# A change to a kernel

A Trainium2 kernel in raw Bass for eight cores. Each change is traced through the code before it is run; then its result is given, and at the end why.

## The inputs

The reference program's inputs, by name, type and shape, before any split over the cores:

~~~text
x: float32 [64, 64, 112, 112]
L0_conv_weight: float32 [64, 64]
L0_conv_bias: float32 [64]
L0_conv_offsets: int32 [64, 2]
L1_conv_weights: float32 [64, 8]
~~~

## The kernel

This version passes the check below.

~~~python
from contextlib import ExitStack
import concourse.bass as bass
from concourse import mybir
import numpy as np
CORES = 8
P = 128
C = 64
BATCH, H, W = 64, 112, 112
IMAGES = BATCH // CORES
HALVES = P // C
HALF_ROWS = H // HALVES
HALF = HALF_ROWS * W
IMAGE = C * H * W
SHARE = IMAGES * IMAGE
NORM_GROUPS = 32
MEMBERS = P // NORM_GROUPS
PAD = 3
HALO = -(-(PAD * W + PAD) // 64) * 64
BANK = 512
PIECE = 4 * W
PIECES = HALF // PIECE
GROUP_PIECES = 2
GROUP = GROUP_PIECES * PIECE
GROUPS = HALF // GROUP
CHUNK_GROUPS = ((0, 2), (2, 4), (4, 6), (6, 7))
CHUNKS = len(CHUNK_GROUPS)
IMAGE_BUFS = 5
SHIFT_BUFS = 2
SLOTS = 3
LAYER1_AFTER = [(0,) * GROUPS, (0, 0, 0, 0, 2, 1, 1)] + [(0, 0, 1, 2, 2, 1, 1)] * (IMAGES - 3) \
    + [(0, 0, 1, 0, 0, 2, 0)]
STATS_PIECES = [(0, 0, 0, 1, 2, 2, 2), (2, 4, 1, 2, 5, 0, 0)] + [(1, 0, 2, 5, 6, 0, 0)] * (IMAGES - 3) + [(0,) * GROUPS]
PIECES_BETWEEN = (1, 2)
LAYER1_BETWEEN = 2
LAST_STATS_AFTER, LAST_ROOT_AFTER = 2, 3
EPS = 1e-5
assert HALF % GROUP == 0 and PIECE <= BANK and all(sum(pieces) == PIECES for pieces in STATS_PIECES[1:-1])
assert IMAGES * IMAGE + 2 * HALO < 1 << 24
TAPS = 8
TAP_STRIDE = TAPS // 2
TAP_COLUMNS = P + (TAPS - 1) * HALVES
IDENTITY, SAME_GROUP, FIRST_TAP = 0, P, 2 * P
PARITY = FIRST_TAP + TAP_COLUMNS
ROW_LIMIT = PARITY + HALVES
SIGNS = ROW_LIMIT + HALVES
W0_ROW = SIGNS + MEMBERS - 1
W1_ROW = W0_ROW + C
BIAS = W1_ROW + TAPS
PARAMETERS = BIAS + 1
def chunk_of(g):
    return next(j for j, (first, end) in enumerate(CHUNK_GROUPS) if first <= g < end)
def chunk_span(j):
    first, end = CHUNK_GROUPS[j]
    return slice(first * GROUP, end * GROUP)
def build(nc, x, offsets, parameters, out):
    f32, i32 = mybir.dt.float32, mybir.dt.int32
    ALU, ACT, AX = mybir.AluOpType, mybir.ActivationFunctionType, mybir.AxisListType.X
    x_images = x[HALO:HALO + SHARE].rearrange("(n p f) -> n p f", n=IMAGES, p=P)
    x_elements = x.rearrange("(n o) -> n o", o=1)
    out_images = out.rearrange("b c h w -> (b c h w)").rearrange("(n p f) -> n p f", n=IMAGES, p=P)
    with ExitStack() as ctx:
        def sb(name, shape, dt=f32):
            return ctx.enter_context(nc.sbuf_tensor(name, shape, dt))
        def sem(name):
            return ctx.enter_context(nc.semaphore(name))
        images = [sb(f"images{b}", [P, HALF]) for b in range(IMAGE_BUFS)]
        shifted = [sb(f"shifted{s}", [P, HALF]) for s in range(SHIFT_BUFS)]
        square_out = sb("square_out", [P, GROUP])
        params = sb("params", [P, PARAMETERS])
        group_mean = sb("group_mean", [P, P])
        group_share = sb("group_share", [P, P])
        w0_blocks = sb("w0_blocks", [P, P])
        w1_diagonals = sb("w1_diagonals", [P, TAPS, P])
        w1_blocks = sb("w1_blocks", [P, P])
        w0_scaled = sb("w0_scaled", [P, 2, P])
        w1_scaled = sb("w1_scaled", [P, 2, P])
        bias0 = sb("bias0", [P, 2, 1])
        bias1 = sb("bias1", [P, 2, 1])
        shift_guess = sb("shift_guess", [P, 2, 1])
        group_bias = sb("group_bias", [P, 1])
        bn = sb("bn", [P, PIECES, 6])
        moments = sb("moments", [P, MEMBERS + 1])
        x1_sums = sb("x1_sums", [P, 2, 2, GROUPS])
        x1_totals = sb("x1_totals", [P, 2])
        x_stats_g = sb("x_stats_g", [P, 2, MEMBERS + 1])
        x1_stats_g = sb("x1_stats_g", [P, 2])
        small = sb("small", [P, 2, 6])
        offs = sb("offs", [P, 2], i32)
        offs_f = sb("offs_f", [P, 2])
        flat_shift = sb("flat_shift", [P, 2])
        start = sb("start", [P, GROUPS], i32)
        index = sb("index", [P, IMAGES, GROUPS], i32)
        col_mask = sb("col_mask", [P, 2, PAD], i32)
        row_mask = sb("row_mask", [P, 2, PAD], i32)
        slots = [ctx.enter_context(nc.psum_tensor(f"slot{s}", [P, GROUP_PIECES, BANK], f32)) for s in range(SLOTS)]
        stats_ps = ctx.enter_context(nc.psum_tensor("stats_ps", [P, BANK], f32))
        mean_ps = ctx.enter_context(nc.psum_tensor("mean_ps", [P, BANK], f32))
        params_loaded, offsets_loaded = sem("params_loaded"), sem("offsets_loaded")
        matrices_ready, w1_spread, w1_placed = sem("matrices_ready"), sem("w1_spread"), sem("w1_placed")
        w1_taken = sem("w1_taken")
        starts_ready, index_ready = sem("starts_ready"), sem("index_ready")
        x_loaded = [[sem(f"x_loaded{b}_{j}") for j in range(CHUNKS)] for b in range(IMAGE_BUFS)]
        stored = [[sem(f"stored{b}_{j}") for j in range(CHUNKS)] for b in range(IMAGE_BUFS)]
        gathered = [[sem(f"gathered{s}_{j}") for j in range(CHUNKS)] for s in range(SHIFT_BUFS)]
        edges_fixed = sem("edges_fixed")
        l0_filled, l1_filled = sem("l0_filled"), sem("l1_filled")
        l0_added, l1_evacuated = sem("l0_added"), sem("l1_evacuated")
        squares_summed = sem("squares_summed")
        moments_ready, stats_ready = sem("moments_ready"), sem("stats_ready")
        variance_ready, root_ready = sem("variance_ready"), sem("root_ready")
        weights_ready, mean_ready, bias_ready = sem("weights_ready"), sem("mean_ready"), sem("bias_ready")
        masks_ready = sem("masks_ready")
        dve_step = sem("dve_step")
        identity = params[:, IDENTITY:IDENTITY + P]
        same_group = params[:, SAME_GROUP:SAME_GROUP + P]
        def column(at):
            return params[:, at:at + 1]
        bias_in = column(BIAS)
        def image(n):
            return images[n % IMAGE_BUFS]
        def image_uses(n):
            return n // IMAGE_BUFS + 1
        def shift_buf(n):
            return shifted[n % SHIFT_BUFS]
        def group(t, g):
            return t[:, g * GROUP:(g + 1) * GROUP].rearrange("p (b c) -> p b c", b=GROUP_PIECES)
        def products_in(slot):
            return slots[slot][:, :, 0:PIECE]
        chains = [("x", 0), ("x1", 0), ("x", 1)]
        for n in range(2, IMAGES):
            chains += [("x", n), ("x1", n - 1)]
        chains.append(("x1", IMAGES - 1))
        def x_chain(n):
            return chains.index(("x", n))
        def x1_chain(n):
            return chains.index(("x1", n))
        TOTAL = IMAGES * GROUPS
        following = {}
        order, done = [], 0
        for n in range(IMAGES):
            for g in range(GROUPS):
                count = LAYER1_AFTER[n][g]
                following[n, g] = range(done, done + count)
                order += [(0, n * GROUPS + g)] + [(1, t) for t in following[n, g]]
                done += count
            if n == 0:
                between = range(LAYER1_BETWEEN)
                order += [(1, t) for t in between]
                done = LAYER1_BETWEEN
        rest = range(done, TOTAL)
        order += [(1, t) for t in rest]
        place = {item: k for k, item in enumerate(order)}
        def slot_of(layer, t):
            return place[layer, t] % SLOTS
        block = ctx.enter_context(nc.Block())
        @block.sync
        def _(sp):
            def load(n):
                for j in range(CHUNKS):
                    if n >= IMAGE_BUFS:
                        sp.wait_ge(stored[n % IMAGE_BUFS][j], 16 * image_uses(n - IMAGE_BUFS))
                    sp.dma_start(image(n)[:, chunk_span(j)], x_images[n, :, chunk_span(j)]) \
                        .then_inc(x_loaded[n % IMAGE_BUFS][j], 16)
            def store(n):
                for j, (first, end) in enumerate(CHUNK_GROUPS):
                    sp.wait_ge(l1_evacuated, n * GROUPS + end)
                    sp.dma_start(out_images[n, :, chunk_span(j)], image(n)[:, chunk_span(j)]) \
                        .then_inc(stored[n % IMAGE_BUFS][j], 16)
            sp.dma_start(offs[:], offsets[:, :]).then_inc(offsets_loaded, 16)
            sp.dma_start(params[:], parameters[:, :]).then_inc(params_loaded, 16)
            for n in range(IMAGES):
                if n > 0:
                    sp.wait_ge(gathered[(n - 1) % SHIFT_BUFS][0], 16 * ((n - 1) // SHIFT_BUFS + 1))
                load(n)
                if n + 1 >= IMAGE_BUFS and n + 1 < IMAGES:
                    store(n + 1 - IMAGE_BUFS)
            sp.wait_ge(gathered[(IMAGES - 1) % SHIFT_BUFS][CHUNKS // 2 - 1], 16 * ((IMAGES - 1) // SHIFT_BUFS + 1))
            for n in range(IMAGES - IMAGE_BUFS, IMAGES):
                store(n)
            for b in range(IMAGE_BUFS):
                for j in range(CHUNKS):
                    sp.wait_ge(stored[b][j], 16 * len(range(b, IMAGES, IMAGE_BUFS)))
        @block.gpsimd
        def _(pool):
            nc.gpsimd.iota(start[:], [[GROUP, GROUPS]], base=HALO, channel_multiplier=HALF).then_inc(starts_ready, 1)
            pool.wait_ge(params_loaded, 16)
            for j in range(TAPS):
                nc.gpsimd.tensor_scalar(w1_diagonals[:, j, :], identity, column(W1_ROW + j), None, ALU.mult) \
                    .then_inc(w1_spread, 1)
            for n in range(IMAGES):
                pool.wait_ge(index_ready, n + 1)
                if n > 0:
                    pool.wait_ge(x_loaded[n % IMAGE_BUFS][0], 16 * image_uses(n))
                for j, (first, end) in enumerate(CHUNK_GROUPS):
                    if n >= SHIFT_BUFS:
                        pool.wait_ge(l0_filled, (n - SHIFT_BUFS) * GROUPS + end)
                    nc.gpsimd.indirect_dma_start(
                        shift_buf(n)[:, chunk_span(j)], None, x_elements,
                        bass.IndirectOffsetOnAxis(ap=index[:, n, first:first + 1], axis=0)) \
                        .then_inc(gathered[n % SHIFT_BUFS][j], 16)
        @block.scalar
        def _(act):
            def square(n, g):
                t = n * GROUPS + g
                act.wait_ge(l0_added, t + 1)
                if t > 0:
                    act.wait_ge(squares_summed, t)
                nc.scalar.activation(group(square_out, 0), group(image(n), g), ACT.Square,
                                     bias=shift_guess[:, n % 2, :],
                                     accum_out=x1_sums[:, n % 2, 1, g:g + 1]).then_inc(squares_summed, 1)
            def layer1(t):
                n, g = divmod(t, GROUPS)
                if g == 0:
                    act.wait_ge(bias_ready, x1_chain(n) + 1)
                act.wait_ge(l1_filled, t + 1)
                nc.scalar.activation(group(image(n), g), products_in(slot_of(1, t)), ACT.Identity,
                                     bias=bias1[:, n % 2, :]).then_inc(l1_evacuated, 1)
            def root(number, layer):
                act.wait_ge(variance_ready, number + 1)
                nc.scalar.activation(small[:, layer, 2:3], small[:, layer, 1:2], ACT.Sqrt).then_inc(root_ready, 1)
            act.wait_ge(w1_placed, 1)
            nc.scalar.activation(w1_blocks[:], mean_ps[:, 0:P], ACT.Identity).then_inc(w1_taken, 1)
            root(0, 0)
            for n in range(IMAGES):
                for g in range(GROUPS):
                    if g == 2 and n > 1:
                        root(x1_chain(n - 1), 1)
                    if g == GROUPS - 1 and 0 < n < IMAGES - 1:
                        root(x_chain(n + 1), 0)
                    if g > 0:
                        square(n, g - 1)
                    elif n > 1:
                        square(n - 1, GROUPS - 1)
                    for t in following[n, g]:
                        layer1(t)
                if n == 0:
                    square(0, GROUPS - 1)
                    root(x1_chain(0), 1)
                    for t in between:
                        if t == 0:
                            root(x_chain(1), 0)
                        layer1(t)
            square(IMAGES - 1, GROUPS - 1)
            for t in rest:
                if t == rest[0] + LAST_ROOT_AFTER:
                    root(x1_chain(IMAGES - 1), 1)
                layer1(t)
        @block.vector
        def _(dve):
            steps = 0
            def then(ins):
                nonlocal steps
                steps += 1
                ins.then_inc(dve_step, 1)
                dve.wait_ge(dve_step, steps)
            V = nc.vector
            dve.wait_ge(offsets_loaded, 16)
            then(V.tensor_copy(offs_f[:], offs[:]))
            then(V.scalar_tensor_tensor(flat_shift[:, 0:1], offs_f[:, 0:1], float(W), offs_f[:, 1:2],
                                        ALU.mult, ALU.add))
            dve.wait_ge(starts_ready, 1)
            for n in range(IMAGES):
                V.tensor_scalar(index[:, n, :], start[:], flat_shift[:, 0:1], float(n * IMAGE), ALU.add, ALU.add) \
                    .then_inc(index_ready, 1)
            dve.wait_ge(params_loaded, 16)
            for k in range(PAD):
                V.tensor_scalar(row_mask[:, 0, k:k + 1], offs_f[:, 0:1], float(k), column(ROW_LIMIT),
                                ALU.add, ALU.is_lt)
                V.tensor_scalar(row_mask[:, 1, k:k + 1], offs_f[:, 0:1], float(k), column(ROW_LIMIT + 1),
                                ALU.add, ALU.is_gt)
                V.tensor_scalar(col_mask[:, 0, k:k + 1], offs_f[:, 1:2], float(k), 0.0, ALU.add, ALU.is_lt)
                last = V.tensor_scalar(col_mask[:, 1, k:k + 1], offs_f[:, 1:2], float(k), float(PAD - 1),
                                       ALU.add, ALU.is_gt)
            then(last)
            V.tensor_scalar(group_mean[:], same_group, 1 / MEMBERS, None, ALU.mult)
            V.tensor_scalar(group_share[:], same_group, 1 / (MEMBERS * HALF), None, ALU.mult).then_inc(matrices_ready, 1)
            by_half = w0_blocks[:].rearrange("p (o h) -> p h o", h=HALVES)
            for h in range(HALVES):
                ins = V.tensor_scalar(by_half[:, h, :], params[:, W0_ROW:W0_ROW + C], column(PARITY + h), None, ALU.mult)
            then(ins)
            def x_stats(n, k):
                first = k * PIECE // GROUP
                if k * PIECE == chunk_span(chunk_of(first)).start:
                    dve.wait_ge(x_loaded[n % IMAGE_BUFS][chunk_of(first)], 16 * image_uses(n))
                return V.bn_stats(bn[:, k, :], image(n)[:, k * PIECE:(k + 1) * PIECE])
            def x_moments():
                then(V.bn_aggr(moments[:, 0:2], bn[:].rearrange("p k s -> p (k s)")))
                V.tensor_scalar(moments[:, 2:MEMBERS + 1], params[:, SIGNS:SIGNS + MEMBERS - 1], moments[:, 0:1], None,
                                ALU.mult).then_inc(moments_ready, 1)
            def x_variance(n):
                s, stats = small[:, 0, :], x_stats_g[:, n % 2, :]
                dve.wait_ge(stats_ready, x_chain(n) + 1)
                then(V.tensor_copy(stats, stats_ps[:, 0:MEMBERS + 1]))
                V.scalar_tensor_tensor(shift_guess[:, n % 2, :], stats[:, 0:1], -1.0, group_bias[:],
                                       ALU.mult, ALU.subtract)
                contrasts = stats[:, 2:MEMBERS + 1]
                then(V.scalar_tensor_tensor(s[:, 3:MEMBERS + 2], contrasts, 1.0, contrasts, ALU.mult, ALU.mult,
                                            accum_out=s[:, 0:1]))
                V.tensor_scalar(s[:, 1:2], s[:, 0:1], stats[:, 1:2], EPS, ALU.add, ALU.add) \
                    .then_inc(variance_ready, 1)
            def x1_moments(n):
                dve.wait_ge(squares_summed, (n + 1) * GROUPS)
                V.reduce_sum(x1_totals[:], x1_sums[:, n % 2, :, :], AX).then_inc(moments_ready, 1)
            def x1_variance(n):
                s = small[:, 1, :]
                dve.wait_ge(stats_ready, x1_chain(n) + 1)
                then(V.tensor_copy(x1_stats_g[:], stats_ps[:, 0:2]))
                then(V.tensor_tensor(s[:, 0:1], x1_stats_g[:, 0:1], shift_guess[:, n % 2, :], ALU.add))
                then(V.scalar_tensor_tensor(s[:, 4:5], s[:, 0:1], s[:, 0:1], x1_stats_g[:, 1:2],
                                            ALU.mult, ALU.subtract))
                V.tensor_scalar(s[:, 1:2], s[:, 4:5], -1.0, EPS, ALU.mult, ALU.add).then_inc(variance_ready, 1)
            def weights(number, layer, n):
                s = small[:, layer, :]
                dve.wait_ge(root_ready, number + 1)
                then(V.reciprocal(s[:, 0:1], s[:, 2:3]))
                then(V.scalar_tensor_tensor(s[:, 3:4], s[:, 0:1], s[:, 1:2], s[:, 0:1], ALU.mult, ALU.mult))
                then(V.tensor_scalar(s[:, 4:5], s[:, 3:4], -0.5, 1.5, ALU.mult, ALU.add))
                if layer == 0:
                    V.tensor_scalar(w0_scaled[:, n % 2, :], w0_blocks[:], s[:, 0:1], s[:, 4:5], ALU.mult, ALU.mult) \
                        .then_inc(weights_ready, 1)
                else:
                    then(V.tensor_tensor(s[:, 3:4], s[:, 0:1], s[:, 4:5], ALU.mult))
                    V.scalar_tensor_tensor(w1_scaled[:, n % 2, :], w1_blocks[:], s[:, 3:4], identity,
                                           ALU.mult, ALU.add).then_inc(weights_ready, 1)
            def bias(number, layer, n):
                dve.wait_ge(mean_ready, number + 1)
                if layer == 0:
                    ins = V.tensor_tensor(bias0[:, n % 2, :], bias_in, mean_ps[:, 0:1], ALU.subtract)
                else:
                    ins = V.tensor_tensor(bias1[:, n % 2, :], x1_stats_g[:, 0:1], mean_ps[:, 0:1], ALU.subtract)
                ins.then_inc(bias_ready, 1)
                if layer == 0:
                    dve.wait_ge(bias_ready, number + 1)
            def edge(n, j):
                dve.wait_ge(gathered[n % SHIFT_BUFS][j], 16 * (n // SHIFT_BUFS + 1))
                mean = x_stats_g[:, n % 2, 0:1].unsqueeze(2)
                here = chunk_span(j)
                rows = (here.stop - here.start) // W
                for side, at in ((0, 0), (1, HALF - PAD * W)):
                    if here.start <= at < here.stop:
                        outer = shift_buf(n)[:, at:at + PAD * W].rearrange("p (h w) -> p h w", w=W)
                        then(V.copy_predicated(outer, row_mask[:, side, :].unsqueeze(2).to_broadcast([P, PAD, W]),
                                               mean.to_broadcast([P, PAD, W])))
                columns = bass.AP(tensor=shift_buf(n), offset=here.start,
                                  ap=[[HALF, P], [W, rows], [W - PAD, 2], [1, PAD]])
                V.copy_predicated(
                    columns, col_mask[:].unsqueeze(1).to_broadcast([P, rows, 2, PAD]),
                    mean.unsqueeze(3).to_broadcast([P, rows, 2, PAD])).then_inc(edges_fixed, 1)
            def layer0(n, g):
                t = n * GROUPS + g
                dve.wait_ge(l0_filled, t + 1)
                V.scalar_tensor_tensor(group(image(n), g), products_in(slot_of(0, t)), bias0[:, n % 2, :],
                                       group(image(n), g), ALU.add, ALU.add,
                                       accum_out=x1_sums[:, n % 2, 0, g:g + 1]).then_inc(l0_added, 1)
            for k in range(PIECES):
                ins = x_stats(0, k)
            then(ins)
            x_moments()
            dve.wait_ge(stats_ready, 1)
            then(V.tensor_copy(group_bias[:], stats_ps[:, MEMBERS + 1:MEMBERS + 2]))
            x_variance(0)
            weights(0, 0, 0)
            edge(0, 0)
            bias(0, 0, 0)
            def next_pieces(n, first, end):
                for k in range(first, end):
                    ins = x_stats(n, k)
                    if k == PIECES - 1:
                        then(ins)
                        x_moments()
            for n in range(IMAGES):
                has_next = n + 1 < IMAGES
                taken = 0
                for g in range(GROUPS):
                    if g == GROUPS - 1 and n > 0 and has_next:
                        x_variance(n + 1)
                        edge(n + 1, 0)
                        weights(x_chain(n + 1), 0, n + 1)
                    layer0(n, g)
                    if g + 2 < GROUPS and g + 2 == CHUNK_GROUPS[chunk_of(g + 2)][0]:
                        edge(n, chunk_of(g + 2))
                    if n > 1:
                        if g == 0:
                            x1_moments(n - 1)
                        if g == 1:
                            x1_variance(n - 1)
                        if g == 2:
                            weights(x1_chain(n - 1), 1, n - 1)
                        if g == 3:
                            bias(x1_chain(n - 1), 1, n - 1)
                    if has_next:
                        next_pieces(n + 1, taken, taken + STATS_PIECES[n][g])
                        taken += STATS_PIECES[n][g]
                        if g == GROUPS - 1 and n > 0:
                            bias(x_chain(n + 1), 0, n + 1)
                if n == 0:
                    x1_moments(0)
                    next_pieces(1, taken, taken + PIECES_BETWEEN[0])
                    taken += PIECES_BETWEEN[0]
                    x1_variance(0)
                    next_pieces(1, taken, taken + PIECES_BETWEEN[1])
                    taken += PIECES_BETWEEN[1]
                    dve.wait_ge(w1_taken, 1)
                    weights(x1_chain(0), 1, 0)
                    bias(x1_chain(0), 1, 0)
                    next_pieces(1, taken, PIECES)
                    x_variance(1)
                    edge(1, 0)
                    weights(x_chain(1), 0, 1)
                    bias(x_chain(1), 0, 1)
            x1_moments(IMAGES - 1)
            x1_variance(IMAGES - 1)
            weights(x1_chain(IMAGES - 1), 1, IMAGES - 1)
            bias(x1_chain(IMAGES - 1), 1, IMAGES - 1)
        @block.tensor
        def _(pe):
            def products(weight, source, g, slot):
                from_, into = group(source, g), products_in(slot)
                for k in range(GROUP_PIECES):
                    ins = nc.tensor.matmul(into[:, k, :], weight, from_[:, k, :], start=True, stop=True)
                return ins
            def slot_free(layer, t):
                before = place[layer, t] - SLOTS
                if before >= 0:
                    used_by, number = order[before]
                    pe.wait_ge(l1_evacuated if used_by else l0_added, number + 1)
            def layer0(n, g):
                t = n * GROUPS + g
                if g == 0:
                    pe.wait_ge(weights_ready, x_chain(n) + 1)
                if g == CHUNK_GROUPS[chunk_of(g)][0]:
                    pe.wait_ge(edges_fixed, n * CHUNKS + chunk_of(g) + 1)
                slot_free(0, t)
                products(w0_scaled[:, n % 2, :], shift_buf(n), g, slot_of(0, t)).then_inc(l0_filled, 1)
            def layer1(t):
                n, g = divmod(t, GROUPS)
                if g == 0:
                    pe.wait_ge(weights_ready, x1_chain(n) + 1)
                slot_free(1, t)
                products(w1_scaled[:, n % 2, :], image(n), g, slot_of(1, t)).then_inc(l1_filled, 1)
            def x_group_stats(number):
                pe.wait_ge(moments_ready, number + 1)
                if number > 0:
                    pe.wait_ge(bias_ready, number)
                nc.tensor.matmul(stats_ps[:, 0:MEMBERS + 1], group_mean[:], moments[:], start=True, stop=True) \
                    .then_inc(stats_ready, 1)
            def x1_group_stats(number):
                pe.wait_ge(moments_ready, number + 1)
                pe.wait_ge(bias_ready, number)
                nc.tensor.matmul(stats_ps[:, 0:2], group_share[:], x1_totals[:],
                                 start=True, stop=True).then_inc(stats_ready, 1)
            def mean_product(number, layer, n):
                pe.wait_ge(weights_ready, number + 1)
                weight, mean = ((w0_scaled[:, n % 2, :], x_stats_g[:, n % 2, 0:1]),
                                (w1_scaled[:, n % 2, :], x1_stats_g[:, 0:1]))[layer]
                nc.tensor.matmul(mean_ps[:, 0:1], weight, mean, start=True, stop=True).then_inc(mean_ready, 1)
            pe.wait_ge(matrices_ready, 1)
            pe.wait_ge(params_loaded, 16)
            nc.tensor.matmul(stats_ps[:, MEMBERS + 1:MEMBERS + 2], group_mean[:], bias_in, start=True, stop=True)
            pe.wait_ge(w1_spread, TAPS)
            for j in range(TAPS):
                at = FIRST_TAP + (TAPS - 1 - j) * HALVES
                ins = nc.tensor.matmul(mean_ps[:, 0:P], params[:, at:at + P], w1_diagonals[:, j, :],
                                       start=j == 0, stop=j == TAPS - 1)
            ins.then_inc(w1_placed, 1)
            x_group_stats(0)
            pe.wait_ge(w1_taken, 1)
            mean_product(0, 0, 0)
            for n in range(IMAGES):
                for g in range(GROUPS):
                    layer0(n, g)
                    if n > 1:
                        if g == 1:
                            x1_group_stats(x1_chain(n - 1))
                        if g == 3:
                            mean_product(x1_chain(n - 1), 1, n - 1)
                    for t in following[n, g]:
                        layer1(t)
                    if 0 < n < IMAGES - 1 and g == GROUPS - 1:
                        mean_product(x_chain(n + 1), 0, n + 1)
                    if 0 < n < IMAGES - 1 and g == GROUPS - 2:
                        x_group_stats(x_chain(n + 1))
                if n == 0:
                    x1_group_stats(x1_chain(0))
                    mean_product(x1_chain(0), 1, 0)
                    for t in between:
                        layer1(t)
                        if t == 0:
                            x_group_stats(x_chain(1))
                    mean_product(x_chain(1), 0, 1)
            last = x1_chain(IMAGES - 1)
            for t in rest:
                layer1(t)
                if t == rest[0] + LAST_STATS_AFTER:
                    x1_group_stats(last)
                if t == TOTAL - GROUPS:
                    mean_product(last, 1, IMAGES - 1)
def _constants():
    partition = np.arange(P)
    half, member = partition % HALVES, partition % MEMBERS
    same_group = np.kron(np.eye(NORM_GROUPS), np.ones((MEMBERS, MEMBERS)))
    first_tap = (partition // HALVES * TAP_STRIDE * HALVES + half)[:, None]
    taps = (np.arange(TAP_COLUMNS)[None, :] - (TAPS - 1) * HALVES - first_tap) % P == 0
    parity = np.stack([half == 0, half == 1], axis=1)
    far = 4 * H
    limits = np.stack([np.where(half == 0, 0, -far), np.where(half == 1, PAD - 1, far)], axis=1)
    signs = np.array([[1, 1, -1, -1], [1, -1, 1, -1], [1, -1, -1, 1]])[:, member].T
    return np.concatenate([np.eye(P), same_group, taps, parity, limits, signs], axis=1).astype(np.float32)
def kernel(**inputs):
    import concourse.bacc as bacc
    from concourse.bass_utils import run_bass_kernel_spmd
    nc = bacc.Bacc("TRN2", target_bir_lowering=False, num_devices=CORES)
    w0, w1, b0, offsets = (np.repeat(np.asarray(inputs[name]), HALVES, axis=0) for name in
                           ("L0_conv_weight", "L1_conv_weights", "L0_conv_bias", "L0_conv_offsets"))
    shared = {"in_offsets": offsets,
              "in_parameters": np.concatenate([_constants(), w0, w1, b0[:, None]], axis=1)}
    x = np.ascontiguousarray(inputs["x"]).reshape(-1)
    around = np.zeros(HALO, x.dtype)
    x = np.concatenate([around, x, around])
    per_core = [{"in_x": x[c * SHARE:(c + 1) * SHARE + 2 * HALO], **shared}
                for c in range(CORES)]
    args = [nc.dram_tensor(name, a.shape, mybir.dt.from_np(a.dtype), kind="ExternalInput").ap()
            for name, a in per_core[0].items()]
    out = nc.dram_tensor("out", (IMAGES, C, H, W), mybir.dt.float32, kind="ExternalOutput").ap()
    build(nc, *args, out)
    results = run_bass_kernel_spmd(nc, per_core, core_ids=list(range(CORES))).results
    return np.concatenate([r["out"] for r in results])
~~~

## The check

Each version is built for the chip and then run in the instruction-level simulator with its race detector on. The run must end, and the outputs must be finite and agree with the reference within bounds. A version can fail by a data race, a semaphore race, a deadlock, NaN or inf, wrong values, a read of memory that it has not written, or a refusal by the build. The simulator fills memory that was never written with NaN and refuses most reads of bytes that still belong to an earlier tile.

## Change 1, to the kernel above

~~~diff
--- before.py
+++ after.py
@@ -416,8 +416,11 @@
         def _(pe):
             def products(weight, source, g, slot):
                 from_, into = group(source, g), products_in(slot)
-                for k in range(GROUP_PIECES):
-                    ins = nc.tensor.matmul(into[:, k, :], weight, from_[:, k, :], start=True, stop=True)
+                first, second = slice(0, P // 2), slice(P // 2, P)
+                for rows, k, opens in ((first, 0, True), (second, 1, True), (first, 1, False), (second, 0, False)):
+                    for columns in (first, second):
+                        ins = nc.tensor.matmul(into[columns, k, :], weight[rows, columns], from_[rows, k, :],
+                                               start=opens, stop=not opens)
                 return ins
             def slot_free(layer, t):
                 before = place[layer, t] - SLOTS
~~~

### Trace

1. One hunk, inside `products` on the tensor queue.
   - `first, second = slice(0, P // 2), slice(P // 2, P)` gives partitions 0–63 and 64–127.
   - The old loop issued two K=128, M=128 matmuls, one per bank of the slot. The new loop issues eight K=64, M=64 matmuls. It touches `weight[rows, columns]`, `from_[rows, k, :]` and both banks of `slots[slot]`.
   - `start` and `stop` now come from `opens`. `then_inc` still goes on the returned `ins`, so `l0_filled` and `l1_filled` count as before.

2. Written out for any call, as rows / bank k / output partitions / start:
   - m1: 0–63, k0, 0–63, True. m2: 0–63, k0, 64–127, True.
   - m3: 64–127, k1, 0–63, True. m4: 64–127, k1, 64–127, True.
   - m5: 0–63, k1, 0–63, False. m6: 0–63, k1, 64–127, False.
   - m7: 64–127, k0, 0–63, False. m8: 64–127, k0, 64–127, False.

3. Are shapes and placements legal? `weight` is [128,128], so `weight[rows, columns]` is [64,64]. `from_[rows, k, :]` is [64,448], and the output is [64,448] fp32, 1792 of the bank's 2048 bytes. Operand partitions start at 0 or 64 and output partitions at 0 or 64, which are allowed tile positions. Both inputs share their start partition. Nothing here is refused.

4. Is the arithmetic complete? Bank 0 outputs 0–63 get m1 + m7, the two halves of K. Outputs 64–127 get m2 + m8. Bank 1 gets m3 + m5 and m4 + m6. Each contribution appears exactly once.

5. Could a `start=True` wipe a neighbour's accumulation bits? m2 clears bank 0 in quadrants 2 and 3 only, while m1 owns quadrants 0 and 1. m3 and m4 divide bank 1 in the same way. All four opening matmuls precede the four additions, so in issue order m5 to m8 add onto set bits. The sums would be right if the writes were kept apart.

6. Is the slot free at entry, and does the completion count still mean completion? `slot_free` runs before `products` and waits for the previous user's `l0_added` or `l1_evacuated`. For order index 0 to 2 there is no previous user; index 3 returns to slot 0 after a wait. The increment sits on m8. Matmuls are described as ending in program order, so the readers on the vector and scalar queues still follow all eight. Those cross-engine edges stay.

7. Are the matmuls kept apart among themselves? The array positions are m1 and m5 at (0,0), m2 and m6 at (0,64), m3 and m7 at (64,0), m4 and m8 at (64,64). The Trainium skill's PSUM page says different row tiles cannot access one bank at the same time and that software must synchronise them. Column tiles may share a bank on disjoint partitions, so m1 with m2 closes, as does m3 with m4.

8. Now m3 against m5. Both write bank 1, partitions 0–63, columns 0–447, from row tiles 64 and 0. No wait stands between them; the loop contains only `nc.tensor.matmul`. The TensorE page has matmuls on different tiles starting about 4 ns apart. m5 reuses m1's tile position, and m3 began a few nanoseconds after m1, so when m1's stream ends and m5 may begin, m3 can still be writing its last columns. The alternation of banks separates m1 from m3 but not m3 from m5.

9. The same pairing occurs for m4/m6 in bank 1 partitions 64–127, m1/m7 in bank 0 partitions 0–63, and m2/m8 in bank 0 partitions 64–127. Does program order close it? Order of start and of end does not forbid overlap, and the PSUM page reports exactly this pair of row tiles in one bank and quadrant raising the collision error at four or more columns. Here the width is 448. The question stays open in the code.

10. Trips: the first call is `layer0(0, 0)` in slot 0, a middle one is `layer0(3, 3)`, and the last is `layer1(55)`. All run the same eight matmuls, so the hazard is present from the first product. Across calls, consecutive order entries use different slots, hence different banks; the full-height statistics matmuls use `stats_ps` and `mean_ps`.

11. Weighing: legality, accumulation bits, sums and cross-engine waits hold, and no wait count changed, so no hang arises. What remains is unordered writes by two row tiles into one PSUM bank and quadrant, met in the first `products` call. The forecast is a bank conflict reported as a data race; wrong sums would be only its consequence.

Verdict before the run: it fails with a data race (chance of passing: 20 in 100).

### Result

The version failed with a data race.

~~~text
PsumBankConflict: PSUM bank conflict (core 0): PE WRITE(slot0) and the earlier PE WRITE(slot0) both use PSUM bank 1, partitions 0-31, and nothing orders them: the earlier instruction is PE instruction #14 and engine PE is only synchronized with PE instructions through #10. PSUM collision: two Tensor Engine matmuls from different row tiles (stationary operands at SBUF partitions 64 and 0, tiling mode 64x64) write the same PSUM bank quadrant (partitions 0-63 and 0-63) without ordering. The PE array runs different row tiles of one tiling mode concurrently; on trn2 this is NRT error 1004 (PSUM_COLLISION) at 4 or more fp32 columns per matmul and silently wrong sums at 1-2 columns.
Prior Instruction I-1426 :  PE Matmult out=[dt.float32@slot0_set+512:[[1024, 64], [1, 448]]] in=[dt.float32@shifted0_set+401856:[[6272, 64], [1, 448]], dt.float32@w0_scaled_set+16384:[[256, 64], [1, 64]]] start_tensor_calc=True stop_tensor_calc=False tile_size=(64, 64) tile_position=(64, 0) 
Current Instruction I-1428 :  PE Matmult out=[dt.float32@slot0_set+512:[[1024, 64], [1, 448]]] in=[dt.float32@shifted0_set+448:[[6272, 64], [1, 448]], dt.float32@w0_scaled_set:[[256, 64], [1, 64]]] start_tensor_calc=False stop_tensor_calc=True tile_size=(64, 64) tile_position=(0, 0) 
~~~

## Trying a fix

Steps 8 and 9 found this fault. The prior I-1426 is `m3`, tile position (64, 0), writing bank 1 of `slot0`; the current I-1428 is `m5`, tile position (0, 0). A completion wait between openings and additions must order them, and likewise the other three pairs.

~~~diff
--- before.py
+++ after.py
@@ -105,4 +105,5 @@
         edges_fixed = sem("edges_fixed")
         l0_filled, l1_filled = sem("l0_filled"), sem("l1_filled")
+        products_opened = sem("products_opened")
         l0_added, l1_evacuated = sem("l0_added"), sem("l1_evacuated")
         squares_summed = sem("squares_summed")
@@ -415,11 +416,18 @@
         @block.tensor
         def _(pe):
+            opened = 0
             def products(weight, source, g, slot):
+                nonlocal opened
                 from_, into = group(source, g), products_in(slot)
                 first, second = slice(0, P // 2), slice(P // 2, P)
-                for rows, k, opens in ((first, 0, True), (second, 1, True), (first, 1, False), (second, 0, False)):
-                    for columns in (first, second):
-                        ins = nc.tensor.matmul(into[columns, k, :], weight[rows, columns], from_[rows, k, :],
-                                               start=opens, stop=not opens)
+                for opens, tiles in ((True, ((first, 0), (second, 1))), (False, ((first, 1), (second, 0)))):
+                    for rows, k in tiles:
+                        for columns in (first, second):
+                            ins = nc.tensor.matmul(into[columns, k, :], weight[rows, columns], from_[rows, k, :],
+                                                   start=opens, stop=not opens)
+                    if opens:
+                        opened += 1
+                        ins.then_inc(products_opened, 1)
+                        pe.wait_ge(products_opened, opened)
                 return ins
             def slot_free(layer, t):
~~~

`m4` raises `products_opened` when it completes, and matmuls complete in program order, so the wait puts `m1` to `m4` before `m5` to `m8`. The counter rises once per call, to 112, and its only waiter follows its increment, so no deadlock arises. Consecutive calls use other banks, and slot reuse waits for evacuation. The remaining risk is a detector that does not accept `m4` as covering `m3`, or an accumulation complaint hidden so far; both look small. Chance of passing: 89 in 100.

The patched version passed the check.

The run confirms that the check accepts one completion wait per `products` call; the patched version was not run on a chip. The patch cures the fault: `m1` to `m4` have ended before `m5` starts, and all eight 64x64 products remain. It gives up overlap between the opening and the adding four, `m1` with `m5` included, though only pairs from different row tiles in one bank and quadrant needed the order. No other place needs mending.

## Why change 1 failed

The rule comes from the Trainium skill's PSUM page: different row tiles of one tiling mode may not write one bank and quadrant at the same time, and software must separate them. Before the change, `products` used full 128-row matmuls with no row tiles, so queue order was enough.

A chip would be harmed: the page measured error 1004 at four or more fp32 columns, and here there are 448. This kernel on a chip: not run.

The trace in hindsight. The forecast was right. Steps 8 and 9 decided it: step 8 names the pair that the detector reported, and step 9 refuses to let program order close it. Both hold. The sibling pairs listed in step 9 were not reached by the message; the added wait in the patched version orders them as well, and its run reported none. Step 8's timing of m5 against m3 is an inference that no run shows, but the verdict needs only the missing wait.

To carry over. When matmuls of different row tiles of one tiling mode write one PSUM bank and quadrant, whether or not they add to the same sums, check that a completion wait or an explicit drain stands between the writes of different row tiles. Queue order and alternating banks do not supply it.
